# A change to a kernel

A Trainium2 kernel in raw Bass. Each change is traced through the code before it is run; then its result is given, and at the end why.

## The inputs

From the reference program:

~~~python
kernel_name = 'mk_vit_tower_cls_d1_tok_img1024_r4_911b40'
~~~

The reference program's inputs, by name, type and shape:

~~~text
x: float32 [32, 3, 256, 256]
cls_tok: float32 [1, 1, 256]
L0_tok_scharr: float32 [2, 1, 3, 3]
L0_attn_W1: float32 [256, 1024]
L0_attn_b1: float32 [1024]
L0_attn_W2: float32 [256, 256]
L0_attn_b2: float32 [256]
L0_attn_gamma: float32 [256]
L0_attn_beta: float32 [256]
L0_ffn_r1_w: float32 [128, 262]
L0_ffn_r1_b: float32 [128]
L0_ffn_r2_w: float32 [32, 128]
L0_ffn_w_up: float32 [32, 1024, 256]
L0_ffn_w_down: float32 [32, 256, 512]
L0_ffn_a_up: float32 [16, 256, 256]
L0_ffn_a_down: float32 [16, 256, 128]
~~~

## The kernel

This version passes the check below. Parts that the changes do not touch are left out, as marked.

~~~python
from contextlib import ExitStack
import numpy as np
import concourse.bass as bass
from concourse import mybir
P = 128
C3 = 3
D = 256
R = 256
S = R + 1
H = 16
DH = D // H
NE = 32
# ... lines 13 to 95 left out
def build(nc, x, cls_rows, w1, b1uv, b1qk, w2, b2, gb, taps, r1w, r1s, r1m, r1b, r2w, wexp, consts, out,
          NB=32, CAP=321):
# ... lines 98 to 100 left out
    NTOK = NB * S
    JN = NB // 4
    CH = JN * S
    ctx = ExitStack()
    with ctx:
        names = set()
        def sb(name, shape, dt=f32):
            return ctx.enter_context(nc.sbuf_tensor(name, shape, dt))
        def sem(name):
            assert name not in names
            names.add(name)
            return ctx.enter_context(nc.semaphore(name))
        def dram(name, shape, dt=f32):
            return nc.dram_tensor(name, shape, dt, kind="Internal").ap()
        token_rows = dram("token_rows", [NTOK + SLOTS, ROW])
# ... lines 116 to 123 left out
        slot_token = sb("slot_token", [P, 3 * NE], i32)
# ... lines 125 to 127 left out
        early = ExitStack()
        def s0(name, shape, dt=f32):
            return early.enter_context(nc.sbuf_tensor(name, shape, dt))
# ... lines 131 to 147 left out
        early.close()
        setup = ExitStack()
        stage = setup.enter_context(nc.sbuf_tensor("stage", [P, 6440], f32))
        zeros = setup.enter_context(nc.sbuf_tensor("zeros", [P, GTOT // P], f32))
        setup.close()
        low = ExitStack()
        tail_r = ExitStack()
        tail_r.enter_context(nc.sbuf_tensor("gap1", [P, 22752 + 5 * D], f32))
        ztk, xftk = (tail_r.enter_context(nc.sbuf_tensor(n, [P, 2, 2, P], f32r)) for n in ("ztk", "xftk"))
        sttk = tail_r.enter_context(nc.sbuf_tensor("sttk", [96, P], f32r))
        tail_r.close()
        pool_ = low.enter_context(nc.sbuf_tensor("shared", [P, POOL_COLS], f32))
# ... lines 160 to 167 left out
        ph1 = ExitStack()
        def s1(name, shape, dt=f32):
            return ph1.enter_context(nc.sbuf_tensor(name, shape, dt))
# ... lines 171 to 192 left out
        ps_all = ctx.enter_context(nc.psum_tensor("ps_s", [P, 2, 2, 2, D], f32))
        ps_s = [ps_all[:, i] for i in range(2)]
        ps_av = [ctx.enter_context(nc.psum_tensor(f"ps_av{i}", [P, 512], f32)) for i in range(2)]
        ps_f = [ctx.enter_context(nc.psum_tensor(f"ps_f{i}", [P, 512], f32)) for i in range(2)]
# ... lines 197 to 206 left out
        x_loaded, gray_a, gray_sum, gray_out = (sem(n) for n in ("x_loaded", "gray_a", "gray_sum", "gray_out"))
        halo_loaded = [sem(f"halo_loaded{i}") for i in range(2)]
# ... lines 209 to 252 left out
        base_loaded, loaded, zeroed, filled, zero_set = (sem(n) for n in ("base_loaded", "loaded", "zeroed", "filled", "zero_set"))
        su_dve, su_act, su_pool, su_pe = sem("su_dve"), sem("su_act"), sem("su_pool"), sem("su_pe")
# ... lines 255 to 274 left out
        conv_done, abs_done, h0_done, h0b_done = (sem(n) for n in ("conv_done", "abs_done", "h0_done", "h0b_done"))
        stat_a, ve_a, rs_a, xn_done, xt_ps, xt_hi, xt_done = (sem(n) for n in ("stat_a", "ve_a", "rs_a", "xn_done", "xt_ps", "xt_hi", "xt_done"))
        q_dup, q_hi, q_ready, k_dup, k_hi, k_ready = (sem(n) for n in ("q_dup", "q_hi", "q_ready", "k_dup", "k_hi", "k_ready"))
        qk_ps, qk_act, uv_ps, uv_sum, uv_act = (sem(n) for n in ("qk_ps", "qk_act", "uv_ps", "uv_sum", "uv_act"))
        cls_ps, cls_act, cls_ready, scores, attn, av_ps, av_out = (sem(n) for n in ("cls_ps", "cls_act", "cls_ready", "scores", "attn", "av_ps", "av_out"))
        clt_ps, clt_out = sem("clt_ps"), sem("clt_out")
        cls_kept, avt_ps, y_done = (sem(n) for n in ("cls_kept", "avt_ps", "y_done"))
        stat_z, ve_z, rs_z, z_done, zt_ps, zt_hi, zt_done, w2_ps, h2_done, h2_out = (sem(n) for n in ("stat_z", "ve_z", "rs_z", "z_done", "zt_ps", "zt_hi", "zt_done", "w2_ps", "h2_done", "h2_out"))
        stat_h, ve_h, rs_h, xf_done, xf_out, axf_done = (sem(n) for n in ("stat_h", "ve_h", "rs_h", "xf_done", "xf_out", "axf_done"))
        ratio_a, ratio, sq_root, st_raw, st_hi, st_done, st_ps, xft_ps, xft_hi, xft_done, stt_done, r1_ps, pre_done = (sem(n) for n in ("ratio_a", "ratio", "sq_root", "st_raw", "st_hi", "st_done", "st_ps", "xft_ps", "xft_hi", "xft_done", "stt_done", "r1_ps", "pre_done"))
# ... lines 285 to 306 left out
        by_image = token_rows[0:NTOK, :].rearrange("(b s) w -> b s w", s=S)
# ... lines 308 to 323 left out
            def link(ins, value=None):
                tally[0] += 1
                assert value is None or value == tally[0], (value, tally[0])
                ins.then_inc(s, 1)
                eng.wait_ge(s, tally[0])
            link.tally = tally
            return link
        hid_load = [sem(f"hid_load{c}") for c in range(4)]
        hid_act, lg_ps, dlog_done, exp_done, den_done, nrm_done = (sem(n) for n in ("hid_act", "lg_ps", "dlog_done", "exp_done", "den_done", "nrm_done"))
# ... lines 333 to 335 left out
        ct_dve, ct_pe, ct_act, ct_pool, ct_xt, ct_st, cls_out, fr_dve, pre_late = (sem(n) for n in (
# ... lines 337 to 339 left out
        pre_out = sem("pre_out")
        bna, bnz, bnh = (sem(n) for n in ("bna", "bnz", "bnh"))
# ... lines 342 to 350 left out
        READ = {"B0": (xt_done, 1, 1), "E": (cls_act, 1, 1), "D0": (y_done, 2, 1), "D1": (y_done, 2, 2),
                "A0": (abs_done, 2, 1), "G0": (pre_done, 1, 1), "B1": (qk_act, 2, 1), "D2": (zt_done, 1, 1),
                "B2": (qk_act, 2, 2), "A1": (abs_done, 2, 2), "D3": (h2_done, 1, 1),
                "B3": (uv_sum, 2, 1), "B4": (uv_sum, 2, 2), "F0": (xft_done, 1, 1)}
# ... lines 355 to 368 left out
        images = ExitStack()
        block = images.enter_context(nc.Block())
        @block.tensor
# ... lines 372 to 666 left out
        @block.scalar
# ... lines 668 to 878 left out
        @block.vector
# ... lines 880 to 1317 left out
        @block.gpsimd
# ... lines 1319 to 1413 left out
        @block.sync
        def _(sp):
            def body(n, r):
                a, b, c, d, e, gm = n + 2, n + 1, n, n - 1, n - 2, n + 4
                def load_hid(c, images):
                    sp.dma_start(hid[c][:, 0:images * R].rearrange("p (m t) -> p m t", t=R),
                                 pre_dram[c * JN:c * JN + images].rearrange("m p t -> p m t")).then_inc(hid_load[c], 16)
                if n == NB - 1:
                    sp.wait_ge(qk_ps, 2 * NB)
                    sp.wait_ge(uv_ps, 2 * NB)
                    sp.wait_ge(pre_out, 16 * LATE)
                    load_hid(2, JN)
                    load_hid(1, JN)
                    sp.wait_ge(gray_out, 16 * NB)
                    load_hid(0, JN)
                if n == NB:
                    sp.wait_ge(pre_late, 16 * (JN - 2))
                    sp.wait_ge(k_ready, NB)
                    sp.wait_ge(scores, 4 * NB)
                    load_hid(3, JN - 2)
                    sp.wait_ge(h2_done, d + 1)
                    for hf in range(2):
                        sp.dma_start(out[bass.ds(d * S + 1 + 128 * hf, 128), :], h2[:, hf, :]).then_inc(h2_out, 16)
                    sp.wait_ge(ct_dve, VH_)
                    sp.dma_start(out[0:NTOK, :].rearrange("(b s) w -> b s w", s=S)[:, 0, :], h2k[B, :]).then_inc(cls_out, 16)
                    sp.wait_ge(xf_done, d + 1)
                    for hf in range(2):
                        sp.dma_start(token_rows[bass.ds(d * S + 1 + 128 * hf, 128), 0:D], xf[:, hf, :]).then_inc(xf_out, 16)
                    sp.wait_ge(ct_dve, XF_)
                    sp.dma_start(by_image[:, 0, 0:D], xfk[B, :]).then_inc(cls_out, 16)
                    return
                if n == -2:
                    load_x(sp, 0)
                    sp.dma_start(cst[:, :], consts).then_inc(base_loaded, 16)
                    sp.dma_start(tapf, taps).then_inc(base_loaded, 16)
                    sp.dma_start(clsf, cls_rows).then_inc(base_loaded, 16)
                    sp.wait_ge(zero_set, 1)
                    sp.dma_start(gray_dram.rearrange("(p n) -> p n", p=P), zeros[:, :]).then_inc(zeroed, 16)
                    for o, i in loads:
                        sp.dma_start(o, i).then_inc(loaded, 16)
                    sp.wait_ge(su_pool, 1)
                    for k in range(3):
                        sp.dma_start(r1stf[32 * k:32 * k + 6, :], r1s).then_inc(loaded, 16)
                    sp.wait_ge(zeroed, 16)
                    store_gray(sp, 0)
                    load_x(sp, 1)
                    load_halo(sp, 0)
                    store_gray(sp, 1)
                    load_x(sp, 2)
                    load_halo(sp, 1)
                    sp.dma_start(token_rows[NTOK:NTOK + SLOTS, :].rearrange("(n p) w -> p n w", p=P), fill[:, :, :]).then_inc(filled, 16)
                    sp.dma_start(out[NTOK:NTOK + SLOTS, :].rearrange("(n p) w -> p n w", p=P), fill[:, :, 0:D]).then_inc(filled, 16)
                if grayed(gm):
                    store_gray(sp, gm)
                if grayed(gm + 1) and gm + 1 > AHEAD:
                    load_x(sp, gm + 1)
                if grayed(gm):
                    sp.wait_ge(conv_done, 2 * (gm - 1))
                    load_halo(sp, gm)
                if has(d):
                    sp.wait_ge(h2_done, d + 1)
                    for hf in range(2):
                        sp.dma_start(out[bass.ds(d * S + 1 + 128 * hf, 128), :], h2[:, hf, :]).then_inc(h2_out, 16)
                if has(e):
                    sp.wait_ge(pre_done, e + 1)
                    sp.dma_start(pre_dram[bass.ds(e, 1), :, :].rearrange("o p t -> (o p) t"), pre[:, :]).then_inc(pre_out if e < LATE else pre_late, 16)
                if has(d):
                    sp.wait_ge(xf_done, d + 1)
                    for hf in range(2):
                        sp.dma_start(token_rows[bass.ds(d * S + 1 + 128 * hf, 128), 0:D], xf[:, hf, :]).then_inc(xf_out, 16)
            steps(sp, body)
            sp.wait_ge(h2_out, 32 * NB)
            sp.wait_ge(xf_out, 32 * NB)
            sp.wait_ge(cls_out, 32)
        images.close()
        def tiles(k, n):
            return ps_s[k][:, :, :, :].rearrange("p a k q -> p (a k q)")[:, 0:n * NE].rearrange("p (t e) -> p t e", e=NE)
        ph1.close()
        WAU = 2 * 2 * INTER
        WDN = WAU + 2 * 2 * AINTER
        WCOL = WDN + 5 * D
        WMID = WDN // 2
        raw_stack = low
# ... lines 1497 to 1502 stand in the diff
        BITS = 30
        SCV = 1048
        SCA = CH - SCV
        LEV = 1 << 15
        TINY = 2.0 ** -126
        ROUND = 1.5 * 2.0 ** 23
        H3 = 3 * NE
        score_e, cand_x, rank, weighed = (region(ex0 + CH * k, [P, CH]) for k in range(4))
        score_a = region(ex0 + 4 * CH, [P, SCA])
        junk_v, junk_a = weighed[:, 0:CH], rank[:, 0:SCA]
        picked = expd
        LO, HI, HP = NQ * P // 2, NQ * H3 // 2, NQ * 2 * H3 // 2
        at_lo = [region(LO * k, [P, NQ, P], bf16) for k in range(2)]
        at_hi = [region(2 * LO + HI * k, [P, NQ, H3], bf16) for k in range(2)]
        hi_pt = [region(2 * LO + 2 * HI + HP * k, [P, NQ, 2 * H3], bf16) for k in range(2)]
        assert ex0 + 4 * CH + SCA <= 27712 and 2 * LO + 2 * HI + 2 * HP <= 27712
        iota_h = s2("iota_h", [P, H3], bf16)
        iota_l = s2("iota_l", [P, P], bf16)
        code2 = s2("code2", [P, NQ, 2], bf16)
        hi_two = s2("hi_two", [P, 2, NQ, 2], bf16)
        lo_two = s2("lo_two", [P, 2, NQ, 2], bf16)
        gap_e = s2("gap_e", [P, NQ])
        pair = s2("pair", [P, NQ])
        mine = s2("mine", [P, 2, NQ])
        ia = s2("ia", [P, 2, NQ], i32)
        ib = s2("ib", [P, 2, NQ], i32)
        slot1 = s2("slot1", [P, 2, NQ])
        slot_i = s2("slot_i", [P, 2, NQ], i32)
        vacant = s2("vacant", [P, H3])
        source = s2("source", [P, H3])
        meta = s2("meta", [P, NQ, ROW - D])
        clsk = s2("clsk", [P, P])
        unit = s2("unit", [P, 1], i32)
        cut = s2("cut", [P, 1], i32)
        cand = s2("cand", [P, 1], i32)
        base = s2("base", [P, 1], i32)
        takef = s2("takef", [P, 1])
        takei = s2("takei", [P, 1], i32)
        tally2 = s2("tally2", [P, 2], f32r)
        shift2 = s2("shift2", [P, 2])
        same_e = s2("same_e", [P, P], f32r)
        cutf = s2("cutf", [P, 1])
        cnt = s2("cnt", [P, 2])
        cnt_a = s2("cnt_a", [P, 2])
        big_c = s2("big_c", [P, 2])
        one_c = s2("one_c", [P, 1])
        above_n = s2("above_n", [P, 2])
        offset = s2("offset", [P, 1])
        pieces = ((0, 22), (22, 44), (44, NQ))
        groups = [(k, min(32, NT - 32 * k)) for k in range((NT + 31) // 32)]
        banks = [ps_av[0], ps_av[1], ps_f[0], ps_f[1]]
        se = score_e.rearrange("p (j s) -> p j s", s=S)
        block_stack = ExitStack()
        block = block_stack.enter_context(nc.Block())
        rt_dve, gap_done, meta_ready, clsk_ready, consts_set = (sem(n) for n in ("rt_dve", "gap_done", "meta_ready", "clsk_ready", "consts_set"))
        se_ps, secls_ps, se_act, se_ready, cand_set, counted, signs, totals, cut_set = (sem(n) for n in (
            "se_ps", "secls_ps", "se_act", "se_ready", "cand_set", "counted", "signs", "totals", "cut_set"))
        sign_done, x_act, x_dve, sum_ps, off_step, off_set, v_ready, kept_ready, vt_ps, vcls_ps = (sem(n) for n in (
            "sign_done", "x_act", "x_dve", "sum_ps", "off_step", "off_set", "v_ready", "kept_ready", "vt_ps", "vcls_ps"))
        hot_hi, hip_done, hot_done, inv_ps, meta_out = (sem(n) for n in ("hot_hi", "hip_done", "hot_done", "inv_ps", "meta_out"))
        @block.sync
        def _(sp):
            for m in range(2):
                sp.dma_start(raw[m][:, 0:WDN], wexp[m, :, 0:WDN]).then_inc(up_load[m], 16)
            sp.dma_start(raw[0][:, WDN:WCOL], wexp[0, :, WDN:WCOL]).then_inc(down_load[0], 16)
            sp.wait_ge(meta_ready, 1)
            for c in range(4):
                for hf in range(2):
                    sp.dma_start(by_image[c * JN:(c + 1) * JN, 1 + 128 * hf:129 + 128 * hf, D:ROW].rearrange("b p w -> p b w"),
                                 meta[:, 4 * hf + c:NT:8, :]).then_inc(meta_out, 16)
            sp.dma_start(by_image[:, 0, D:ROW], meta[B, NT, :]).then_inc(meta_out, 16)
            sp.wait_ge(meta_out, 144)
        @block.scalar
        def _(act):
            nc.scalar.activation(gap_e[:, :], gap[:, :], ACT.Exp).then_inc(gap_done, 1)
            act.wait_ge(se_ps, 1)
            for b in range(2, 4):
                last = nc.scalar.activation(se[:, 2 * b:2 * b + 2, 1:S], banks[b][:, :].rearrange("p (j s) -> p j s", j=2), ACT.Copy)
            last.then_inc(se_act, 1)
            act.wait_ge(se_ready, 1)
# ... lines 1583 to 1598 left out
            for k in range(2):
                act.wait_ge(hot_hi, k + 1)
                for hf in range(2):
                    o, i = (t[:, 0:NT, 0:H3].rearrange("p (j f c) h -> p f j c h", f=2, c=4)[:, hf] for t in (hi_pt[k], at_hi[k]))
                    nc.scalar.activation(o, i, ACT.Copy, scale=cst[:, CP1 + hf:CP1 + hf + 1])
                nc.scalar.activation(hi_pt[k][:, NT, 0:H3], at_hi[k][:, NT, :], ACT.Copy, scale=0.0).then_inc(hip_done, 1)
        @block.gpsimd
# ... lines 1606 to 1614 left out
        @block.tensor
        def _(pe):
# ... lines 1617 to 1646 left out
            for k in range(2):
                pe.wait_ge(hip_done, k + 1)
                for i, (q0, q1) in enumerate(pieces):
                    pe.wait_ge(hot_done, len(pieces) * k + i + 1)
                    for q in range(q0, q1):
                        last = nc.tensor.matmul(ps_f[0][:, 0:2 * H3], at_lo[k][:, q, :], hi_pt[k][:, q, :],
                                                start=k == 0 and q == 0, stop=k == 1 and q == NQ - 1)
            last.then_inc(inv_ps, 1)
        @block.vector
        def _(dve):
            tally = {}
            def link(ins, s=rt_dve):
                tally[s] = tally.get(s, 0) + 1
                ins.then_inc(s, 1)
                dve.wait_ge(s, tally[s])
# ... lines 1662 to 1671 left out
            nc.vector.tensor_scalar(iota_h[:, :], cst[:, CIO:CIO + H3], -192.0, None, ALU.add)
            nc.vector.tensor_copy(iota_l[:, :], cst[:, CIO:CIO + P])
            link(nc.vector.tensor_copy(code2[:, :, :], cst[:, CTN:CTN + NQ].unsqueeze(2).to_broadcast([P, NQ, 2])))
            nc.vector.tensor_tensor(sign_fs, first, second, ALU.subtract)
            dve.wait_ge(consts_set, 2)
            dve.wait_ge(se_ps, 1)
            for b in range(2):
                last = nc.vector.tensor_copy(se[:, 2 * b:2 * b + 2, 1:S], banks[b][:, :].rearrange("p (j s) -> p j s", j=2))
            dve.wait_ge(secls_ps, 1)
            link(nc.vector.tensor_copy(se[:, :, 0], ps_s[0][:, 0, 0, 0:JN]))
            dve.wait_ge(se_act, 1)
            nc.vector.tensor_scalar(score_a.bitcast(i32), score_e[:, SCV:CH].bitcast(i32), 1, None, ALU.bitwise_or).then_inc(se_ready, 1)
            link(nc.vector.tensor_copy(cand[:, :], unit[:, :]), cand_set)
            for b in range(BITS):
                last_b = b == BITS - 1
                n, bit = CH if last_b else SCV, 1 << (BITS - 1 - b)
                with nc.allow_low_precision(reason="whole numbers up to 2056"):
                    nc.vector.tensor_scalar(junk_v[:, 0:n], score_e[:, 0:n], cand[:, 0:1].bitcast(f32), None, ALU.is_ge, ALU.add,
                                            accum_out=tally2[:, 0:1]).then_inc(counted, 1)
                link(nc.vector.tensor_scalar(base[:, :], cand[:, :], bit | bit >> 1, None, ALU.bitwise_xor))
                dve.wait_ge(totals, b + 1)
                to = (cut, rt_dve) if last_b else (cand, cand_set)
                if last_b:
                    link(nc.vector.tensor_scalar(takei[:, :], ps_s[1][:, 0, 0, 0:1], float(CAP), 1.0, ALU.is_ge, ALU.mult))
                else:
                    link(nc.vector.tensor_scalar(takef[:, :], ps_s[1][:, 0, 0, 0:1], 2.0, ps_s[1][:, 0, 0, 1:2], ALU.mult, ALU.is_ge))
                if b < 22:
                    link(nc.vector.scalar_tensor_tensor(cand[:, :], takef[:, :], float(bit), base[:, :], ALU.mult, ALU.add), cand_set)
                else:
                    if not last_b:
                        link(nc.vector.tensor_scalar(takei[:, :], takef[:, :], float(bit), None, ALU.mult))
                    link(nc.vector.tensor_tensor(to[0][:, :], base[:, :], takei[:, :], ALU.bitwise_or), to[1])
            link(nc.vector.tensor_scalar(cutf[:, :], cut[:, :].bitcast(f32), TINY, None, ALU.max), cut_set)
            link(nc.vector.tensor_scalar(cand_x[:, 0:SCV], score_e[:, 0:SCV], cutf[:, 0:1], float(LEV - 1), ALU.is_gt, ALU.mult))
            link(nc.vector.scalar_tensor_tensor(cand_x[:, 0:SCV], score_e[:, 0:SCV], cutf[:, 0:1], cand_x[:, 0:SCV], ALU.is_ge, ALU.add,
                                                accum_out=cnt[:, 1:2]), x_dve)
            dve.wait_ge(x_act, 1)
            link(nc.vector.tensor_tensor_scan(rank, cand_x, cand_x, 0.0, ALU.add, ALU.bypass))
            dve.wait_ge(off_set, 1)
            for half in range(2):
                h0_, h1_ = half * CH // 2, (half + 1) * CH // 2
                link(nc.vector.scalar_tensor_tensor(weighed[:, h0_:h1_], rank[:, h0_:h1_], offset[:, 0:1], cand_x[:, h0_:h1_],
                                                    ALU.add, ALU.mult), v_ready)
            link(nc.vector.tensor_tensor(clsk[:, 0:NB].rearrange("p (c j) -> p c j", c=4),
                                         weighed.rearrange("p (j s) -> p j s", s=S)[:, :, 0].unsqueeze(1).to_broadcast([P, 4, JN]),
                                         cst[:, CTM:CTM + NB].rearrange("p (c j) -> p c j", c=4), ALU.mult), kept_ready)
            for g_, n in groups:
                dve.wait_ge(vt_ps, g_ + 1)
                q = slice(32 * g_, 32 * g_ + n)
                link(nc.vector.tensor_tensor(picked[:, q, :], tiles(g_, n), sign_fs[:, q, :], ALU.mult))
                nc.vector.tensor_reduce(mine[:, 0, q], picked[:, q, :], AX.X, ALU.max)
                nc.vector.tensor_reduce(mine[:, 1, q], picked[:, q, :], AX.X, ALU.min)
            dve.wait_ge(vcls_ps, 1)
            link(nc.vector.tensor_tensor(picked[0:NB, NT, :], ps_av[0][0:NB, 0:NE], sign_fs[0:NB, NT, :], ALU.mult))
            nc.vector.tensor_reduce(mine[0:NB, 0, NT:NQ], picked[0:NB, NT, :], AX.X, ALU.max)
            link(nc.vector.tensor_reduce(mine[0:NB, 1, NT:NQ], picked[0:NB, NT, :], AX.X, ALU.min))
            nc.vector.tensor_scalar(ia[:, 0, :], mine[:, 0, :], 1.0 / LEV, None, ALU.mult)
            nc.vector.tensor_scalar(ia[:, 1, :], mine[:, 1, :], -1.0 / LEV, None, ALU.mult)
            nc.vector.tensor_scalar(ib[:, 0, :], mine[:, 0, :], 2.0 ** 24, None, ALU.min)
            link(nc.vector.tensor_scalar(ib[:, 1, :], mine[:, 1, :], -2.0 ** 24, -1.0, ALU.max, ALU.mult))
            nc.vector.tensor_scalar(ia[:, :, :], ia[:, :, :], 15, None, ALU.arith_shift_right)
            link(nc.vector.tensor_scalar(ib[:, :, :], ib[:, :, :], LEV - 1, None, ALU.bitwise_and))
            link(nc.vector.tensor_tensor(slot1[:, :, :], ia[:, :, :], ib[:, :, :], ALU.add))
            link(nc.vector.scalar_tensor_tensor(slot_i[:, :, :], slot1[:, :, :], float(CAP), slot1[:, :, :], ALU.is_le, ALU.mult))
            nc.vector.tensor_scalar(ia[:, :, :], slot_i[:, :, :], 7, None, ALU.arith_shift_right)
            link(nc.vector.tensor_scalar(ib[:, :, :], slot_i[:, :, :], P - 1, None, ALU.bitwise_and))
            for k in range(2):
                nc.vector.scalar_tensor_tensor(hi_two[:, k, :, :], who[:, k, :].unsqueeze(2).to_broadcast([P, NQ, 2]), 3.0,
                                               ia[:, k, :].unsqueeze(2).to_broadcast([P, NQ, 2]), ALU.mult, ALU.add)
                last = nc.vector.tensor_copy(lo_two[:, k, :, :], ib[:, k, :].unsqueeze(2).to_broadcast([P, NQ, 2]))
            link(last)
            for k in range(2):
                link(nc.vector.tensor_tensor(by2(at_hi[k]), row2(iota_h, H3), twos(hi_two[:, k, :, :], H3), ALU.is_equal), hot_hi)
            for k in range(2):
                for q0, q1 in pieces:
                    nc.vector.tensor_tensor(by2(hi_pt[k][:, q0:q1, H3:2 * H3]), by2(at_hi[k][:, q0:q1, :]), twos(code2[:, :, :], H3)[:, q0:q1], ALU.mult)
                    nc.vector.tensor_tensor(by2(at_lo[k][:, q0:q1, :]), row2(iota_l, P)[:, q0:q1], twos(lo_two[:, k, :, :], P)[:, q0:q1],
                                            ALU.is_equal).then_inc(hot_done, 1)
            dve.wait_ge(inv_ps, 1)
            nc.vector.tensor_scalar(vacant[:, :], ps_f[0][:, H3:2 * H3], 0.0, None, ALU.is_equal)
            link(nc.vector.tensor_scalar(source[:, :], ps_f[0][:, H3:2 * H3], float(S), -float(S), ALU.mult, ALU.add))
# ... lines 1753 to 1760 stand in the diff
        slot_tiles = [(s0, min(P, CW - s0)) for s0 in range(0, CW, P)]
        ST = len(slot_tiles)
        experts = ExitStack()
        def s3(name, shape, dt=f32):
            return experts.enter_context(nc.sbuf_tensor(name, shape, dt))
        whi = [s3(f"whi{i}", [P, WCOL], f32r) for i in range(2)]
        wlo = [s3(f"wlo{i}", [P, WCOL], f32r) for i in range(2)]
        xet = [s3(f"xet{i}", [P, 2, 2, CW], f32r) for i in range(2)]
        hs = [s3(f"hs{i}", [P, 2, 5, CW], f32r) for i in range(2)]
        xe = [s3(f"xe{i}", [P, ST, ROW]) for i in range(2)]
        s3("over_raw", [P, POOL_COLS + 2 * WCOL - 4 * WCOL - 28 * CW - 2 * ST * ROW])
        ye = [s3(f"ye{i}", [P, ST, D]) for i in range(2)]
        sg = [s3(f"sg{i}", [P, CW]) for i in range(2)]
        hm = [s3(f"hm{i}", [P, CW]) for i in range(2)]
        weight = [s3(f"weight{i}", [P, ST]) for i in range(2)]
        is0 = [s3(f"is0{i}", [P, ST]) for i in range(2)]
        wd = [s3(f"wd{i}", [P, ST]) for i in range(2)]
        xe_load = [sem("xe_load0"), sem("xe_load1")]
        w_hi_up, w_hi_dn, w_lo_up, w_lo_dn, xet_ps, xet_hi, xet_done = (sem(n) for n in ("w_hi_up", "w_hi_dn", "w_lo_up", "w_lo_dn", "xet_ps", "xet_hi", "xet_done"))
        up_ps, gate_act, h_done, h_hi, h_lo, down_ps, ye_done = (sem(n) for n in ("up_ps", "gate_act", "h_done", "h_hi", "h_lo", "down_ps", "ye_done"))
        w_part, w_ready, added, tail_clear = (sem(n) for n in ("w_part", "w_ready", "added", "tail_clear"))
        UPP, DNP = 4, 2
        WPC = WDN // UPP
        up_piece = [(WPC * i, WPC * i + WPC) for i in range(UPP)]
        dn_piece = [(WDN + 640 * i, WDN + 640 * i + 640) for i in range(DNP)]
        def there(m):
            return not isinstance(m, int) or 0 <= m < NE
        def expert_steps(eng, body):
            for n in range(-1, 4):
                body(n, n % 2)
            with eng.Fori(0, (NE - 8) // 2) as i:
                for k in range(2):
# ... lines 1793 to 1800 stand in the diff
        def _(sp):
            def load_up(m, r):
                if there(m):
                    if isinstance(m, int) and m == 2:
                        sp.wait_ge(xe_load[0], 16 * ST)
                    wait(sp, w_lo_up, UPP * (m - 1))
                    sp.dma_start(raw[r][:, 0:WDN], wexp[bass.ds(m, 1), :, 0:WDN].rearrange("o p w -> (o p) w")).then_inc(up_load[r], 16)
            def load_down(m, r):
                if there(m):
                    wait(sp, w_lo_dn, DNP * (m - 1))
                    sp.dma_start(raw[r][:, WDN:WCOL], wexp[bass.ds(m, 1), :, WDN:WCOL].rearrange("o p w -> (o p) w")).then_inc(down_load[r], 16)
            def body(n, r):
                if not isinstance(n, int) or n >= 0:
                    load_down(n + 1, 1 - r)
                load_up(n + 3, 1 - r)
            expert_steps(sp, body)
        @block.tensor
        def _(pe):
            def up(n, r, j):
                if j == 0:
                    pe.wait_ge(w_lo_up, UPP * (n + 1))
                    pe.wait_ge(xet_done, n + 1)
                b = (5 * r + j) % 2
                wait(pe, h_done, 5 * n + j - 1)
                for part in range(2):
                    for kt in range(2):
                        if j < 4:
                            col = kt * 1024 + part * INTER + j * 128
                        else:
                            col = WAU + kt * 2 * AINTER + part * AINTER
                        last = mm3(ps_s[b][:, part, :, :].rearrange("p k q -> p (k q)")[:, 0:CW],
                                   (whi[r][:, col:col + 128], wlo[r][:, col:col + 128]),
                                   (xet[r][:, 0, kt, :], xet[r][:, 1, kt, :]), kt == 0, kt == 1)
                last.then_inc(up_ps, 1)
            assert ST == 3
            def down_part(r, st, j0, j1):
                s0, w = slot_tiles[st]
                for j in range(j0, j1):
                    col = WDN + j * D
                    last = mm3(ps_av[(ST * r + st) % 2][0:w, 0:D], (hs[r][:, 0, j, s0:s0 + w], hs[r][:, 1, j, s0:s0 + w]),
                               (whi[r][:, col:col + D], wlo[r][:, col:col + D]), j == 0, j == 4)
                return last
            def down(m, r, st):
                if not there(m):
                    return
                if st == 0:
                    pe.wait_ge(h_lo, 5 * m + 5)
                    pe.wait_ge(w_lo_dn, DNP * (m + 1))
                wait(pe, ye_done, ST * m + st - 1)
                down_part(r, st, 0, 5).then_inc(down_ps, 1)
            def down_last(m, r):
                pe.wait_ge(h_lo, 5 * m + 4)
                pe.wait_ge(w_lo_dn, DNP * (m + 1))
                wait(pe, ye_done, ST * m)
                down_part(r, 0, 0, 4)
                down_part(r, 1, 0, 4)
                pe.wait_ge(h_lo, 5 * m + 5)
                down_part(r, 0, 4, 5).then_inc(down_ps, 1)
                down_part(r, 1, 4, 5).then_inc(down_ps, 1)
                pe.wait_ge(ye_done, ST * m + 1)
                down_part(r, 2, 0, 5).then_inc(down_ps, 1)
            def turn(m, r):
                if not there(m):
                    return
                pe.wait_ge(xe_load[r], load_count(m, r, 16 * ST))
                wait(pe, xet_done, m)
                for kt in range(2):
                    for st, (s0, w) in enumerate(slot_tiles):
                        last = nc.tensor.transpose(ps_f[kt][:, s0:s0 + w], xe[r][0:w, st, kt * 128:kt * 128 + 128], ident[0:w, 0:w])
                    last.then_inc(xet_ps, 1)
            def body(n, r):
                if there(n):
                    up(n, r, 0)
                    up(n, r, 1)
                if isinstance(n, int) and n == NE:
                    down_last(n - 1, 1 - r)
                    return
                down(n - 1, 1 - r, 0)
                if there(n):
                    up(n, r, 2)
                down(n - 1, 1 - r, 1)
                turn(n + 1, 1 - r)
                if there(n):
                    up(n, r, 3)
                down(n - 1, 1 - r, 2)
                if there(n):
                    up(n, r, 4)
            expert_steps(pe, body)
        @block.scalar
        def _(act):
            def gate(n, r, j):
                act.wait_ge(up_ps, 5 * n + j + 1)
                wait(act, h_done, 5 * n + j - 1)
                b = (5 * r + j) % 2
                nc.scalar.activation(sg[b][:, :], ps_s[b][:, 0, :, :].rearrange("p k q -> p (k q)")[:, 0:CW], ACT.Silu).then_inc(gate_act, 1)
            def split_up(m, r, k, first=False):
                if not there(m) or isinstance(m, int) and m < 2 and not first:
                    return
                if k == 0:
                    act.wait_ge(up_load[r], load_count(m, r, 16))
                    wait(act, up_ps, 5 * (m - 1))
                lo, hi = up_piece[k]
                nc.scalar.activation(whi[r][:, lo:hi], raw[r][:, lo:hi], ACT.Copy).then_inc(w_hi_up, 1)
            def split_down(m, r, k):
                if not there(m):
                    return
                if k == 0:
                    act.wait_ge(down_load[r], load_count(m, r, 16))
                    wait(act, down_ps, ST * (m - 1))
                lo, hi = dn_piece[k]
                nc.scalar.activation(whi[r][:, lo:hi], raw[r][:, lo:hi], ACT.Copy).then_inc(w_hi_dn, 1)
            def weigh(m, r, st):
                if not there(m):
                    return
                if st == 0:
                    act.wait_ge(w_ready, m + 1)
                    wait(act, added, 16 * ST * (m - 1))
                w = slot_tiles[st][1]
                act.wait_ge(down_ps, ST * m + st + 1)
                nc.scalar.activation(ye[r][0:w, st, :], ps_av[(ST * r + st) % 2][0:w, 0:D], ACT.Copy,
                                     scale=weight[r][0:w, st:st + 1]).then_inc(ye_done, 1)
            def turned_hi(m, r):
                if not there(m):
                    return
                wait(act, up_ps, 5 * (m - 1))
                for kt in range(2):
                    act.wait_ge(xet_ps, 2 * m + kt + 1)
# ... lines 1928 to 1936 stand in the diff
                if there(n):
                    gate(n, r, 0)
                split_up(n + 1, 1 - r, 0)
                if there(n):
                    gate(n, r, 1)
                split_up(n + 1, 1 - r, 1)
                weigh(n - 1, 1 - r, 0)
                split_down(n, r, 0)
                if there(n):
                    gate(n, r, 2)
                split_up(n + 1, 1 - r, 2)
                weigh(n - 1, 1 - r, 1)
                turned_hi(n + 1, 1 - r)
                if there(n):
                    gate(n, r, 3)
                split_up(n + 1, 1 - r, 3)
                weigh(n - 1, 1 - r, 2)
                split_down(n, r, 1)
                if there(n):
                    gate(n, r, 4)
            expert_steps(act, body)
        @block.vector
        def _(dve):
            def hidden(n, r, j):
                if not there(n):
                    return
                b = (5 * r + j) % 2
                dve.wait_ge(gate_act, 5 * n + j + 1)
                wait(dve, down_ps, ST * (n - 1))
                o = ps_s[b][:, 1, :, :].rearrange("p k q -> p (k q)")[:, 0:CW]
                wait(dve, h_lo, 5 * n + j - 1)
                if j < 4:
                    nc.vector.tensor_tensor(hm[b][:, :], o, sg[b][:, :], ALU.mult).then_inc(h_done, 1)
                else:
                    nc.vector.scalar_tensor_tensor(hm[b][:, :], o, 0.05, sg[b][:, :], ALU.mult, ALU.mult).then_inc(h_done, 1)
            def hidden_lo(n, r, j):
                if not there(n):
                    return
                b = (5 * r + j) % 2
                dve.wait_ge(h_done, 5 * n + j + 1)
                nc.vector.tensor_copy(hs[r][:, 0, j, :], hm[b][:, :]).then_inc(h_hi, 1)
                dve.wait_ge(h_hi, 5 * n + j + 1)
                nc.vector.tensor_tensor(hs[r][:, 1, j, :], hm[b][:, :], hs[r][:, 0, j, :].bitcast(f32), ALU.subtract).then_inc(h_lo, 1)
            def split_lo(piece, done, ready, count, r):
                lo, hi = piece
                dve.wait_ge(ready, count)
                nc.vector.tensor_tensor(wlo[r][:, lo:hi], raw[r][:, lo:hi], whi[r][:, lo:hi].bitcast(f32), ALU.subtract).then_inc(done, 1)
            def row_weight(m, r):
                dve.wait_ge(xe_load[r], load_count(m, r, 16 * ST))
                wait(dve, ye_done, ST * (m - 1))
                mine = cst[:, CIO + m:CIO + m + 1] if isinstance(m, int) else cst[:, bass.ds(m + CIO, 1)]
                nc.vector.scalar_tensor_tensor(is0[r][:, :], xe[r][:, :, D + 2], mine, xe[r][:, :, D], ALU.is_equal, ALU.mult)
                nc.vector.scalar_tensor_tensor(wd[r][:, :], xe[r][:, :, D + 2], mine, xe[r][:, :, D + 1], ALU.not_equal, ALU.mult).then_inc(w_part, 1)
                dve.wait_ge(w_part, m + 1)
                nc.vector.tensor_tensor(weight[r][:, :], is0[r][:, :], wd[r][:, :], ALU.add).then_inc(w_ready, 1)
            def turned_lo(m, r):
                if not there(m):
                    return
                for kt in range(2):
                    dve.wait_ge(xet_hi, 2 * m + kt + 1)
                    last = nc.vector.tensor_tensor(xet[r][:, 1, kt, :], ps_f[kt][:, 0:CW], xet[r][:, 0, kt, :].bitcast(f32), ALU.subtract)
                last.then_inc(xet_done, 1)
            def up_lo(m, r, k, first=False):
                if there(m) and (first or not isinstance(m, int) or m >= 2):
                    split_lo(up_piece[k], w_lo_up, w_hi_up, UPP * m + k + 1, r)
            def down_lo(m, r, k):
                if there(m):
                    split_lo(dn_piece[k], w_lo_dn, w_hi_dn, DNP * m + k + 1, r)
            def body(n, r):
                if isinstance(n, int) and n == -1:
                    for m in range(2):
                        for k in range(UPP):
                            up_lo(m, m, k, True)
                    turned_lo(0, 0)
                    row_weight(0, 0)
                    return
                hidden(n, r, 0)
                hidden_lo(n, r, 0)
                hidden(n, r, 1)
                up_lo(n + 1, 1 - r, 0)
                hidden_lo(n, r, 1)
                up_lo(n + 1, 1 - r, 1)
                hidden(n, r, 2)
                down_lo(n, r, 0)
                hidden_lo(n, r, 2)
                turned_lo(n + 1, 1 - r)
                hidden(n, r, 3)
                up_lo(n + 1, 1 - r, 2)
                hidden_lo(n, r, 3)
                if there(n + 1):
                    row_weight(n + 1, 1 - r)
                up_lo(n + 1, 1 - r, 3)
                down_lo(n, r, 1)
                hidden(n, r, 4)
                hidden_lo(n, r, 4)
            expert_steps(dve, body)
        @block.gpsimd
        def _(pool):
            last_row = pool.to_reg(NTOK + SLOTS - 1)
            def gather(m):
                if not there(m):
                    return
                r = m % 2
                wait(pool, xet_ps, 2 * (m - 1))
                wait(pool, w_ready, m - 1)
                for st, (s0, w) in enumerate(slot_tiles):
                    nc.gpsimd.indirect_dma_start(
# ... lines 2044 to 2053 stand in the diff
                gather(m + 2)
                wait(pool, added, 16 * ST * m)
                for st, (s0, w) in enumerate(slot_tiles):
                    pool.wait_ge(ye_done, ST * m + st + 1)
                    nc.gpsimd.indirect_dma_start(
                        out=out, out_offset=bass.IndirectOffsetOnAxis(ap=slot_token[0:w, 3 * m + st:3 * m + st + 1], axis=0),
                        in_=ye[m % 2][0:w, st, :], in_offset=None, bounds_check=last_row, oob_is_err=True,
                        compute_op=ALU.add).then_inc(added, 16)
            pool.wait_ge(added, 16 * ST * NE)
        block_stack.close()
        experts.close()
def layouts(x, cls_tok, scharr, W1, b1, W2, b2, gamma, beta, r1_w, r1_b, r2_w, w_up, w_down, a_up, a_down):
    def spread(t):
        return np.broadcast_to(t.reshape(1, -1), (P, t.size))
    def k_tiles(t):
        e, o, i = t.shape
        return t.transpose(0, 2, 1).reshape(e, i // P, P, o).transpose(0, 2, 1, 3).reshape(e, P, i // P * o)
    def two(t):
        return np.repeat(t, NE // NG, 0)
    arrays = dict(
        x=x, cls_rows=spread(cls_tok),
        w1=W1,
        b1uv=spread(b1[0:2 * D]),
        b1qk=b1[2 * D:4 * D].reshape(4, P).T,
        w2=W2, b2=spread(b2),
        gb=np.concatenate([gamma.reshape(2, P).T, beta.reshape(2, P).T], 1),
        taps=np.repeat(scharr.reshape(2, 3, 3).transpose(2, 0, 1).reshape(3, 6), HB, 0), r1w=r1_w.T[0:D], r1s=r1_w.T[D:], r1m=spread(r1_w.T[D]), r1b=r1_b.reshape(HID, 1), r2w=r2_w.T,
        wexp=np.concatenate([k_tiles(w_up), two(k_tiles(a_up)), k_tiles(w_down), two(k_tiles(a_down))], 2),
        consts=constants(x.shape[0]))
    return {k: np.ascontiguousarray(v) for k, v in arrays.items()}
def kernel(x, cls_tok, L0_tok_scharr, L0_attn_W1, L0_attn_b1, L0_attn_W2, L0_attn_b2, L0_attn_gamma, L0_attn_beta,
           L0_ffn_r1_w, L0_ffn_r1_b, L0_ffn_r2_w, L0_ffn_w_up, L0_ffn_w_down, L0_ffn_a_up, L0_ffn_a_down):
    import concourse.bacc as bacc
    from concourse.bass_utils import run_bass_kernel_spmd
    given = (x, cls_tok, L0_tok_scharr, L0_attn_W1, L0_attn_b1, L0_attn_W2, L0_attn_b2, L0_attn_gamma, L0_attn_beta,
             L0_ffn_r1_w, L0_ffn_r1_b, L0_ffn_r2_w, L0_ffn_w_up, L0_ffn_w_down, L0_ffn_a_up, L0_ffn_a_down)
    laid = layouts(*[np.asarray(t) for t in given])
    nb = laid["x"].shape[0]
    nc = bacc.Bacc("TRN2", target_bir_lowering=False, num_devices=1)
    arrays, args = {}, []
    for name, a in laid.items():
        arrays[f"in_{name}"] = a
        args.append(nc.dram_tensor(f"in_{name}", a.shape, mybir.dt.from_np(a.dtype), kind="ExternalInput").ap())
    args.append(nc.dram_tensor("out_rows", [nb * S + SLOTS, D], mybir.dt.float32, kind="ExternalOutput").ap())
    build(nc, *args, NB=nb, CAP=int(CAP_FACTOR * nb * S / NE))
    r = run_bass_kernel_spmd(nc, [arrays], core_ids=[0])
    return r.results[0]["out_rows"][0:nb * S].reshape(nb, S, D)
~~~

## The check

Each version is built for the chip and then run in the instruction-level simulator with its race detector on. The run must end, and the outputs must be finite and agree with the reference within bounds. A version can fail by a data race, a semaphore race, a deadlock, NaN or inf, wrong values, a read of memory that it has not written, or a refusal by the build. The simulator fills memory that was never written with NaN and refuses most reads of bytes that still belong to an earlier tile. The race detector takes semaphore waits and drains, with what follows from them, as order. Queue order serves between TensorE's matmuls and transposes, except in the row-tile case below; on another engine it does not order a compute instruction's write after an earlier compute instruction's read, whatever the distance. It also counts as data races, when nothing orders them, two engines on one PSUM bank and 32-partition quadrant, reads included; two matmuls from different row tiles of one tiling mode into one bank and quadrant; and two Pool instructions in which different Q7 cores both read or both write the same 16 partitions, the cores being counted from each operand's start partition. A wait on an engine's compute instruction covers its earlier compute instructions. Most reads of SBUF or PSUM bytes last written under another tensor's name are refused, padding included.

## Change 1, to the kernel above

~~~diff
--- before.py
+++ after.py
@@ -1497,6 +1497,7 @@
         raw = [raw_stack.enter_context(nc.sbuf_tensor(f"raw{i}", [P, WCOL], f32)) for i in range(2)]
         up_load = [sem("up_load0"), sem("up_load1")]
         down_load = [sem("down_load0"), sem("down_load1")]
+        token_set = sem("token_set")
         router = ExitStack()
         def s2(name, shape, dt=f32):
             return router.enter_context(nc.sbuf_tensor(name, shape, dt))
@@ -1753,8 +1754,7 @@
             nc.vector.tensor_tensor(vacant[:, :], vacant[:, :], cst[:, CEM:CEM + H3], ALU.mult)
             link(nc.vector.tensor_tensor(source[:, :], source[:, :], ps_f[0][:, 0:H3], ALU.add))
             link(nc.vector.tensor_tensor(slot_token[:, :], source[:, :], vacant[:, :], ALU.add))
-            link(nc.vector.memset(slot_token[0:1, 0:H3:3], NTOK))
-        block_stack.close()
+            link(nc.vector.memset(slot_token[0:1, 0:H3:3], NTOK), token_set)
         router.close()
         low.close()
         CW = CAP + CAP % 2
@@ -1793,8 +1793,6 @@
                     body(i * 2 + (4 + k), k)
             for n in range(NE - 4, NE + 1):
                 body(n, n % 2)
-        block_stack = ExitStack()
-        block = block_stack.enter_context(nc.Block())
         def load_count(m, r, per):
             return (m // 2 + 1) * per if isinstance(m, int) else (m + (2 - r)) * (per // 2)
         @block.sync
@@ -1928,9 +1926,11 @@
                     nc.scalar.activation(xet[r][:, 0, kt, :], ps_f[kt][:, 0:CW], ACT.Copy).then_inc(xet_hi, 1)
             def body(n, r):
                 if isinstance(n, int) and n == -1:
+                    act.wait_ge(inv_ps, 1)
                     for m in range(2):
                         for k in range(UPP):
                             split_up(m, m, k, True)
+                    act.wait_ge(token_set, 1)
                     nc.scalar.activation(sg[0][0:1, 0:1], cst[0:1, 0:1], ACT.Silu)
                     turned_hi(0, 0)
                     return
@@ -2044,10 +2044,13 @@
                         out=xe[r][0:w, st, :], out_offset=None, in_=token_rows,
                         in_offset=bass.IndirectOffsetOnAxis(ap=slot_token[0:w, 3 * m + st:3 * m + st + 1], axis=0),
                         bounds_check=last_row, oob_is_err=True).then_inc(xe_load[r], 16)
+            pool.wait_ge(inv_ps, 1)
             for i in range(2):
                 last = nc.gpsimd.memset(xe[i][64:P, ST - 1, :], 0.0)
             last.then_inc(tail_clear, 1)
             pool.wait_ge(tail_clear, 1)
+            pool.wait_ge(meta_out, 144)
+            pool.wait_ge(token_set, 1)
             gather(0)
             gather(1)
             for m in range(NE):
~~~

### Trace

1. Hunks in order.
 - `token_set` semaphore is added.
 - The last router memset of `slot_token` links on `token_set` instead of `rt_dve`, and `block_stack.close()` goes.
 - The new `Block` for the experts goes, so each engine runs from router code straight into expert code.
 - ScalarE at n == -1 gains `wait_ge(inv_ps, 1)` before the `split_up` calls, and `wait_ge(token_set, 1)` before the one-element Silu into `sg[0][0:1, 0:1]`.
 - Pool gains waits on `inv_ps`, `meta_out` 144 and `token_set`.

2. What did the removed boundary order? The router's engine instructions before the experts', and the `meta` DMAs through `sp.wait_ge(meta_out, 144)`. Each expert buffer that overlays a router buffer now needs its first write ordered by a wait or an explicit drain, direct or through a chain.

3. Layout. `shared` and `raw0/1` fill POOL_COLS + 2*WCOL columns; the s2 tensors come next. The expert tensors restart at the pool's base. `over_raw` is sized so that `ye0` starts where `iota_h` started. So whi, wlo, xet, hs, xe lie over `shared`, and ye, sg, hm, weight, is0, wd over the s2 area.

4. whi over `at_lo`: can ScalarE overwrite it early? PE's last matmul increments `inv_ps` after waiting `hip_done` 2 and `hot_done` 6. Those cover ScalarE's reads of `at_hi` and VectorE's earlier reads of `picked` and `at_hi`. `act.wait_ge(inv_ps, 1)` closes it. VectorE's wlo writes follow its own `dve.wait_ge(inv_ps, 1)`, and Pool's tail memsets follow Pool's.

5. PSUM: VectorE reads `ps_f[0]` for `vacant` and `source`. The first expert writer is `turn(0, 0)`, behind `xe_load[0]` >= 48; those gathers follow `pool.wait_ge(token_set, 1)`, which covers both reads. Bank free.

6. raw: `load_up(2, 0)` waits `xe_load[0]` and `w_lo_up` 4, after both splits of raw[0]. `load_down(1, 1)` at n = 0 fills raw[1]'s down part, which no router line shown uses. The names are unchanged.

7. Deadlock? Sync reaches `meta_out` 144 from nine DMAs of 16 (8 + 1). Pool's gathers need meta_out and token_set, neither of which needs Pool's gathers. ScalarE waits for token_set after 8 splits; VectorE sets it before its first `up_lo`. No cycle. `token_set` has one increment, and `link` waits 1 on its own tally.

8. The s2 overlay in bytes, NT = 64, NQ = 65, H3 = 96. iota_h 192, iota_l 256 (448), code2 260 (708), hi_two 520 (1228), lo_two 520 (1748), gap_e 260 (2008), pair 260 (2268), mine, ia, ib, slot1, slot_i 520 each (4868), vacant 384 (5252), source 384 (5636). `meta` thus starts at 5636. Its width ROW - D is at least 3, as column D + 2 is read, so it reaches at least 5636 + 65*3*4 = 6416.
 Expert side: ye0 and ye1 are 3*256*4 = 3072 each, so sg0 starts at 6144, inside `meta`. If each tensor were rounded up to 32 bytes, `meta` would start at 5888 and reach at least 6668, with sg0 at about 6208: still inside.

9. Who reads that byte on partition 0? At width 3 or 4 it is about q = 42 or 31 (below 64 with rounding too), and `meta[:, 4 * hf + c:NT:8, :]` on the sync queue reads all q below 64 on all partitions. Its end is known through `meta_out`.

10. Who writes it? ScalarE's `nc.scalar.activation(sg[0][0:1, 0:1], cst[0:1, 0:1], ACT.Silu)`. Before it stand waits on inv_ps, up_load and token_set. up_load comes from other DMAs. By the Trainium skill on DMA queues, a transfer has landed only at its full semaphore count, and the `up_load` DMAs waited for here were issued before the `meta` DMAs, so their counts show nothing of those. The new `meta_out` wait is on Pool, and ScalarE waits on nothing from Pool before this Silu. The write is unordered against the DMA's read. ScalarE lines 1583-1598 and VectorE lines 1662-1671 are unseen; no printed line supplies the edge.

11. The other s2 overlays: `turned_hi`, `row_weight`, gate and weigh all follow xe_load, hence Pool's `meta_out` wait. VectorE's reads of `source` precede token_set. Only the warm-up Silu is exposed. The gather's DRAM read of token_rows follows meta_out 144.

12. The pool and PSUM overlays hold. The warm-up write into `sg[0]` over `meta` lacks an edge to the meta DMAs; though in time the DMAs probably end long before, the detector counts order, not time. A data race is forecast.

Verdict before the run: it fails with a data race (chance of passing: 13 in 100).

### Result

The version failed with a data race.

~~~text
RaceCondition: Single-core race (core 0)
WRITE(sg0) without proper synchronization with prior op READ(meta) that updates meta_out to 64, but this WRITE only waited on meta_out >= 0. The prior op is SDMA packets on HWDGE queue of SP (qSPDynamicHW) engines 0,1,2,3,4,5,6,7,8,9,10,11,12,13,14,15 (#381 on engine 0).
Prior Instruction I-15573 :  SP DMACopy out=[dt.float32@token_rows_set+566171:[[259, 128], [66563, 8], [1, 3]]] in=[dt.float32@meta_set+15:[[195, 128], [24, 8], [1, 3]]] queue=qSPDynamicHW mode=Copy oob_is_err=True cce_op=AluOpType.bypass single_packet=False ant_dge_precooked=True  update:S[meta_out]+=16
Current Instruction I-17781 : ACT Activation wait:S[token_set]>=1 out=[dt.float32@sg0_set:[[322, 1], [1, 1]]] in=[dt.float32@cst_set:[[1534, 1], [1, 1]], 0, 1, 0] func=ActivationFunctionType.Silu 
~~~

## Trying a fix

Step 10 found this: the Silu writes `sg0` with only `token_set` >= 1 beside it, while the `meta` read that takes `meta_out` to 64, the fourth of nine DMAs, is unordered. ScalarE needs the full 144 itself; Pool's wait comes too late for this write.

~~~diff
--- before.py
+++ after.py
@@ -1932,4 +1932,5 @@
                             split_up(m, m, k, True)
                     act.wait_ge(token_set, 1)
+                    act.wait_ge(meta_out, 144)
                     nc.scalar.activation(sg[0][0:1, 0:1], cst[0:1, 0:1], ACT.Silu)
                     turned_hi(0, 0)
~~~

All nine reads of `meta` now end before the Silu writes `sg0`. The sync queue issues them before any expert load and waits for nothing that ScalarE does after its first splits, so no cycle is added; 144 is the exact total. Other `sg`, `hm` and `ye` writes already follow Pool's wait through `xe_load`. What remains is a second fault resting on left-out Pool or ScalarE lines, which seems unlikely. Chance of passing: 88 in 100.

The patched version passed the check.

The pass confirms that the missing edge on ScalarE was the only fault the check found, and the patch cures it; the patched version was not run on a chip. "before any expert load" is false: three loads from `wexp` precede `sp.wait_ge(meta_ready, 1)`. Given up is only a Silu ahead of the DMAs; `turned_hi(0, 0)` waits for Pool's gathers anyway. "ScalarE needs the full 144 itself" and "comes too late" are loose: a wait on another engine serves if a chain carries it to ScalarE, and before the Silu nothing carries Pool's.

## Why change 1 failed

The Trainium skill's rule on DMA semaphores decides: only the full count shows that all the data has moved, and the count orders only the engine that waits for it or follows that wait. In the passing kernel `sp.wait_ge(meta_out, 144)` with the block boundary gave ScalarE that order. A chip lacks it too and could store a wrong value in `token_rows` (not run there).

The trace in hindsight. The forecast was right, and step 10 decided it: it names the very pair in the message.

Step 8's "sg0 at about 6208" is false under its own rounding: `hs` adds 16 bytes twice, `xe` 28 twice and `over_raw` 8 (if `shared` and `raw` need no rounding), so 6144 + 96 = 6240. Step 3's "`ye0` starts where `iota_h` started" holds only without rounding; with it `ye0` is 96 bytes later. Step 3 is also false in placing `hm`, `weight`, `is0` and `wd` over the s2 area: counted from `iota_h`, the printed s2 tensors end at byte 7524 (8192 with rounding), and `hm0` starts at 8720 (8864). So `row_weight`, and `turned_hi` with its writes to `xet` over `shared`, are not the s2 overlays that step 11 calls them; that they follow `xe_load` is true. Step 5's "both reads" are three, as `source` takes two; `token_set` covers all three.

Step 9's q = 42 at width 3 is the unrounded case and would name the fifth DMA (42 mod 8 = 2). With rounding, `sg0` lies 6240 - 5888 = 352 bytes into `meta`, which is element 88, q = 29 (29 mod 8 = 5): the fourth DMA, as reported.

The message settles the width (3) and that the left-out ScalarE and VectorE lines supply no edge.

To carry over. When a block boundary is removed, check each first write into a buffer that reuses earlier bytes, even a one-element warm-up, for a wait on its own engine, direct or through a chain, that covers the last reads and writes of the old bytes, by engines and by DMAs. A wait added on another engine does not serve unless something carries it over.
